# A change to a kernel

A Trainium2 kernel in raw Bass. Each change is traced through the code before it is run; then its result is given, and at the end why.

## The inputs

From the reference program:

~~~python
kernel_name = 'mk_conv_seq_d2_conv_nhwc512_r4_cb8d41'
~~~

The reference program's inputs, by name, type and shape:

~~~text
x: float32 [4, 16, 16, 128]
L0_conv_ln_g: float32 [128]
L0_conv_ln_b: float32 [128]
L0_conv_wq: float32 [128, 128]
L0_conv_bq: float32 [128]
L0_conv_wv: float32 [128, 128]
L0_conv_bv: float32 [128]
L0_conv_dw_w: float32 [128, 1, 7, 7]
L0_conv_dw_b: float32 [128]
L0_conv_pw_w: float32 [2, 128, 1, 1]
L0_conv_mq_w: float32 [128, 128]
L0_conv_mq_b: float32 [128]
L0_conv_mk_w: float32 [128, 128]
L0_conv_mk_b: float32 [128]
L0_conv_mv_w: float32 [128, 128]
L0_conv_mv_b: float32 [128]
L0_conv_mo_w: float32 [128, 128]
L0_conv_mo_b: float32 [128]
L0_conv_mlp_w: float32 [128, 128]
L0_conv_mlp_b: float32 [128]
L1_conv_w1: float32 [2, 8, 16, 16]
L1_conv_b1: float32 [2, 8, 16]
L1_conv_w2: float32 [2, 8, 16, 16]
L1_conv_b2: float32 [2, 8, 16]
~~~

## The kernel

This version passes the check below. Parts that the changes do not touch are left out, as marked.

~~~python
from contextlib import ExitStack
import numpy as np
import concourse.bass as bass
from concourse import mybir
ALU = mybir.AluOpType
ACT = mybir.ActivationFunctionType
F32 = mybir.dt.float32
F32R = mybir.dt.float32r
AX_X = mybir.AxisListType.X
B, H, W, C = 4, 16, 16, 128
P = 128
HEADS, HD = 8, 16
KS, PAD, R = 7, 3, 2
HG = H // R
KEYS = HG * HG
TILES = B * 2
EPS = 1e-5
SPARSITY = 0.01
COORD = 4.0 * 0.5 * (W - 1)
CONST_W = {"ident": P, "wsd": 2 * P, "winv": 2 * P, "cas": P, "center": P, "dist": 2 * KEYS, "lower": 1,
           "vmask": P, "rowsum": 32, "block": 8, "half": 8}
CONST = {}
# ... lines 23 to 26 left out
CONST_N = _at
VECTORS = ["ln_g", "ln_b", "dw_b", "bq", "bv", "mq_b", "mk_b", "mv_b", "b2n", "mo_b", "b1k", "b1n",
           "b2k", "pw0", "pw1"]
VEC = {n: i for i, n in enumerate(VECTORS)}
NTAP = KS * KS
EARLY_N = P + NTAP + len(VECTORS)
WEIGHTS = ["wqT", "mq", "wvT", "mk", "mv", "moT", "mlp"]
LATE = {n: (i * P, (i + 1) * P) for i, n in enumerate(WEIGHTS)}
# ... lines 35 to 39 left out
LATE_N = _at + P
ROWS = ["ln_g", "ln_b", "bq_img", "mlp_b"]
def tile_tokens(par):
    return [(2 * h2 + par, 2 * w2 + half) for half in range(2) for h2 in range(8) for w2 in range(8)]
# ... lines 44 to 57 left out
PAIRS = [len(frequency_pairs(par)[0]) for par in range(2)]
FIXED = [len(frequency_pairs(par)[1]) for par in range(2)]
def constants():
# ... lines 61 to 63 left out
    def cas(n):
        t = np.arange(n)
        a = 2.0 * np.pi * (np.outer(t, t) % n) / n
        return np.cos(a) + np.sin(a)
# ... lines 68 to 91 left out
    which = np.arange(P) // KEYS
    c["vmask"] = (head[None] % 2 == which[:, None]) * 1.0
    c["rowsum"] = c["vmask"][:, :32]
    c["block"] = (head[:, None] == np.arange(8)[None]) * 1.0
    c["half"] = 0.5 * c["block"]
    return np.concatenate([c[n].reshape(P, -1) for n in CONST_W], axis=1).astype(np.float32)
def picks():
    return np.kron(np.eye(HEADS), np.ones(KEYS)).astype(np.float32)
def reach(k):
    outs = [o for o in range(HG) if 0 <= R * o + k - PAD < H]
    return outs[0], len(outs), R * outs[0] + k - PAD
ALL_TAPS = sorted(((kh, kw) for kh in range(KS) for kw in range(KS)),
                  key=lambda t: -reach(t[0])[1] * reach(t[1])[1])
PE_TAPS = [(3, 3)] + [t for t in ALL_TAPS[3:] if t != (3, 3)][-23:]
FB_AT, OB_AT, LIM_AT = 3, 7, 21
OB_PS_AT, FB3_AT = 4, 19
XN_AT = (1, 3, 6, 7)
CENTER_AT = 12
DVE_TAPS = [t for t in ALL_TAPS if t not in PE_TAPS]
MIX_ORDER = [(0, 0, 0), (0, 0, 1), (1, 0, 0), (4, 1, 0), (4, 1, 1), (1, 0, 1), (0, 1, 0), (0, 1, 1),
             (2, 0, 0), (2, 0, 1), (1, 1, 0), (1, 1, 1), (3, 0, 0), (3, 0, 1), (2, 1, 0), (2, 1, 1),
             (3, 1, 0), (3, 1, 1)]
def build(nc, x_tok, x_chan, early, late, rows, const, pick, out):
    with ExitStack() as ctx:
        def sb(name, shape, dt=F32):
            return ctx.enter_context(nc.sbuf_tensor(name, shape, dt))
        def sem(name):
            return ctx.enter_context(nc.semaphore(name))
# ... lines 120 to 144 left out
        acc = sb("acc", [C, 2, HG, HG * B])
        accs = sb("accs", [C, KEYS * B])
# ... lines 147 to 158 left out
        fb = sb("fb", [C, 4])
# ... lines 160 to 162 left out
        m1 = sb("m1", [C, C])
# ... lines 164 to 174 left out
        vbd = sb("vbd", [P, B, C])
        mx = sb("mx", [P, 2, 2, HEADS])
        pt = sb("pt", [P, 2, 4, 2 * P])
        rs = sb("rs", [C, 2, 2 * P])
        at = sb("at", [C, 2, 2, P])
        mxt = sb("mxt", [HEADS, 2, 2 * P], F32R)
        stats2 = sb("stats2", [P, TILES, 6])
        mv2 = sb("mv2", [P, TILES, 2])
# ... lines 183 to 190 left out
        yc = sb("yc", [C, 2, 2, 2, P])
        ys = sb("ys", [C, 2, 2, 2, P])
        yd = sb("yd", [P, 2, 2, 2, C])
        lim = sb("lim", [C, 2])
        fin = sb("fin", [P, TILES, C])
        bank = [ctx.enter_context(nc.psum_tensor(f"bank{i}", [P, 512], F32)) for i in range(8)]
        ps_s = bank[0:2]
        ps_t = bank[2:4]
        ps_av = bank[4]
        ps_out = bank[5]
        ps_mix = bank[6:8]
        av_bank = (ps_av, ps_mix[0])
        out_bank = (ps_out, ps_mix[1], ps_s[0], ps_s[1])
        mix_bank = ((ps_t[0], ps_t[1]), (ps_av, ps_mix[0]))
        def const_ap(name):
            return cs[:, CONST[name][0]:CONST[name][1]]
        def late_ap(name):
            return lw[:, LATE[name][0]:LATE[name][1]]
        def vec(name):
            i = P + NTAP + VEC[name]
            return ew[:, i:i + 1]
        wq = ew[:, 0:P]
        ident, cas = const_ap("ident"), const_ap("cas")
        wsd = const_ap("wsd").rearrange("p (a n) -> p a n", a=2)
        winv = const_ap("winv").rearrange("p (a n) -> p a n", a=2)
        dconst = const_ap("dist").rearrange("p (a n) -> p a n", a=2)
        block8, half8 = const_ap("block"), const_ap("half")
        mo_g = lw[:, LATE["mo"][0]:LATE["mo"][0] + 2 * P]
        wqq, wvk, wvv, wmlp = (fw[:, i, :] for i in range(4))
        w0, w1, wk, wn = (fl[:, i, :] for i in range(4))
        d_x, d_early, d_rows, d_ident, d_const, d_late, d_xc, d_pick, d_out = (
            sem("d_" + n) for n in ("x0", "early", "rows", "ident", "const", "late", "xc", "pick", "out"))
        d_x = [d_x] + [sem(f"d_x{b}") for b in range(1, B)]
        s_ones, s_mhalf, s_spare = sem("s_ones"), sem("s_mhalf"), sem("s_spare")
        s_stats, s_mv, s_var, s_rstd = sem("s_stats"), sem("s_mv"), sem("s_var"), sem("s_rstd")
        s_nmr, s_xn, s_xn1, s_xg, s_xl = sem("s_nmr"), sem("s_xn"), sem("s_xn1"), sem("s_xg"), sem("s_xl")
        s_colsum, s_qbias, s_qps, s_qimg = sem("s_colsum"), sem("s_qbias"), sem("s_qps"), sem("s_qimg")
        s_diag, s_acc, s_accs = sem("s_diag"), [sem("s_acc0"), sem("s_acc1")], sem("s_accs")
        s_convps, s_conv, s_og = sem("s_convps"), sem("s_conv"), sem("s_og")
        s_pwb, s_gmlp, s_bd1, s_ab, s_abd = (sem("s_" + n) for n in ("pwb", "gmlp", "bd1", "ab", "abd"))
        s_fwps, s_fw, s_fbps, s_fb, s_m1 = (sem("s_" + n) for n in ("fwps", "fw", "fbps", "fb", "m1"))
        s_gps, s_g, s_rows, s_flps, s_fl = (sem("s_" + n) for n in ("gps", "g", "rows", "flps", "fl"))
        s_xc, s_lim, s_obps, s_ob, s_fb3ps, s_fb3, s_ksb, s_iw, s_iwl, s_xch, s_xcl, s_qlo, s_klo, s_negid = (sem("s_" + n) for n in ("xc", "lim", "obps", "ob", "fb3ps", "fb3", "ksb", "iw", "iwl", "xch", "xcl", "qlo", "klo", "negid"))
# ... lines 234 to 236 left out
        s_itps, s_it, s_kps, s_kbd0, s_kbd, s_kbr0, s_kbr, s_vps, s_vbd = (
            sem("s_" + n) for n in ("itps", "it", "kps", "kbd0", "kbd", "kbr0", "kbr", "vps", "vbd"))
        s_mxtps, s_mxt = sem("s_mxtps"), sem("s_mxt")
        s_s, s_mx, s_st, s_exp, s_av, s_rs, s_at = (
            sem("s_" + n) for n in ("s", "mx", "st", "exp", "av", "rs", "at"))
# ... lines 242 to 246 left out
        def window(kh, kw):
            oh, nh, ih = reach(kh)
            ow, nw, iw = reach(kw)
            src = q_img[:, ih:ih + R * nh - 1:R, iw % 2, iw // 2:iw // 2 + nw, :].rearrange("c h w b -> c h (w b)")
            return src, slice(oh, oh + nh), slice(B * ow, B * (ow + nw))
        def tap(kh, kw):
            i = P + kh * KS + kw
            return ew[:, i:i + 1]
        block = ctx.enter_context(nc.Block())
        @block.sync
        def _(sp):
            for b in range(B):
                sp.dma_start(xt[:, 2 * b:2 * b + 2, :], x_tok[:, 2 * b:2 * b + 2, :]).then_inc(d_x[b], 16)
            sp.dma_start(rb[:].rearrange("p a n -> p (a n)"), rows.broadcast_to([P, len(ROWS) * C])).then_inc(d_rows, 16)
            sp.dma_start(lw[:, 0:LATE_N], late).then_inc(d_late, 16)
            sp.dma_start(cs[:, P:CONST_N], const[:, P:CONST_N]).then_inc(d_const, 16)
            sp.dma_start(pk[:], pick).then_inc(d_pick, 16)
            sp.dma_start(xc[:], x_chan).then_inc(d_xc, 16)
# ... lines 265 to 271 left out
        def _(pool):
# ... lines 273 to 281 left out
            for g in range(2):
# ... lines 283 to 285 left out
                pool.tensor_tensor(xg[:, t, :], xn[:, t, :], rb[:, 0:1, :].broadcast_to([P, 4, C]),
                                   ALU.mult).then_inc(s_xg, 1)
                pool.wait_ge(s_xg, g + 1)
                pool.tensor_tensor(xl[:, t, :], xg[:, t, :], rb[:, 1:2, :].broadcast_to([P, 4, C]),
                                   ALU.add).then_inc(s_xl, 1)
            pool.wait_ge(d_xc, 16)
            pool.wait_ge(s_ob, 1)
            tiles = [slice(4 * g, 4 * g + 4) for g in range(2)]
            for t in tiles:
                pool.tensor_tensor(xc[:, t, :], xc[:, t, :], ob[:].unsqueeze(1).broadcast_to([C, 4, P]),
                                   ALU.add).then_inc(s_xc, 1)
            pool.wait_ge(d_late, 16)
            for i, name in enumerate(("w2", "w2T")):
                a = lw[:, LATE[name][0]:LATE[name][0] + 16]
                b = lw[:, LATE[name][0] + 16:LATE[name][1]]
                pool.tensor_tensor(ab[:, 2 * i, :], a, b, ALU.add).then_inc(s_ab, 1)
                pool.tensor_tensor(ab[:, 2 * i + 1, :], a, b, ALU.subtract).then_inc(s_ab, 1)
            pool.wait_ge(d_const, 16)
            for i in range(2):
                w = lw[:, LATE["w1"][0] + 16 * i:LATE["w1"][0] + 16 * i + 16]
                pool.tensor_tensor(bd1[:, i], w.unsqueeze(1).broadcast_to([C, 8, 16]),
                                   block8.unsqueeze(2).broadcast_to([C, 8, 16]), ALU.mult).then_inc(s_bd1, 1)
            pool.wait_ge(s_ab, 4)
            for i in range(4):
                pool.tensor_tensor(abd[:, i], ab[:, i, :].unsqueeze(1).broadcast_to([C, 8, 16]),
                                   half8.unsqueeze(2).broadcast_to([C, 8, 16]), ALU.mult).then_inc(s_abd, 1)
            pool.wait_ge(s_abd, 4)
            pool.wait_ge(d_ident, 16)
            pool.tensor_tensor(m1[:], ident, abd[:, 1].rearrange("p a n -> p (a n)"), ALU.add).then_inc(s_m1, 1)
            def low(dst, whole, high, done):
                pool.tensor_tensor(dst, whole, high.bitcast(F32), ALU.subtract).then_inc(done, 1)
# ... lines 317 to 325 left out
            def keys(b):
                pool.tensor_tensor(kbd[:, b], ksb[:, b:b + 1, :].broadcast_to([C, HEADS, KEYS]),
                                   block8.unsqueeze(2).broadcast_to([C, HEADS, KEYS]), ALU.mult).then_inc(s_kbd, 1)
            def keys_low(b):
                pool.wait_ge(s_kbr, b)
                pool.wait_ge(s_kbd, b)
                low(klo[:, b], kbd[:, b], kbr[:, b], s_klo)
# ... lines 333 to 344 left out
        def _(act):
# ... lines 346 to 351 left out
            for n, (kh, kw) in enumerate(PE_TAPS):
                if n in XN_AT:
                    b = XN_AT.index(n)
                    act.wait_ge(s_nmr, b + 1)
                    act.activation(xn[:, 2 * b + 1, :], xt[:, 2 * b + 1, :], ACT.Identity, bias=nmr[:, b:b + 1],
                                   scale=rstd[:, 2 * b + 1:2 * b + 2]).then_inc(s_xn1, 1)
                act.activation(diag[:, n, :], ident, ACT.Copy, scale=tap(kh, kw)).then_inc(s_diag, 1)
            act.wait_ge(d_late, 16)
            act.activation(gmlp[:], late_ap("mlp"), ACT.Copy, scale=vec("ln_g")).then_inc(s_gmlp, 1)
            for k in range(2):
                act.copy(pwb[:, k, :], vec(f"pw{k}").broadcast_to([C, P])).then_inc(s_pwb, 1)
            act.wait_ge(d_pick, 16)
            act.mul(negpick[:], pk[:], -1.0).then_inc(s_negid, 1)
            act.wait_ge(s_fwps, 1)
            act.copy(fw[:], ps_mix[0][:].rearrange("p (a n) -> p a n", a=4)).then_inc(s_fw, 1)
            act.copy(iw[:, C:2 * C], ps_mix[0][:, 3 * P:4 * P]).then_inc(s_iw, 1)
            act.copy(iw[:, 0:C], ident).then_inc(s_iw, 1)
            act.activation(spare[:, 0:1], spare0[:, 0:1], ACT.Gelu)
            for g in range(2):
                act.wait_ge(s_xc, g + 1)
                act.copy(xch[:, 4 * g:4 * g + 4, :], xc[:, 4 * g:4 * g + 4, :]).then_inc(s_xch, 1)
            act.wait_ge(s_conv, 1)
            act.activation(og[:], conv[:].rearrange("c n b -> c b n"), ACT.Gelu, bias=vec("dw_b")).then_inc(s_og, 1)
            for n, k in enumerate((1, 0)):
                act.wait_ge(s_off, n + 1)
                act.activation(th[:, k], ps_t[k][:, 0:256].rearrange("p (b n) -> p b n", b=B),
                               ACT.Tanh).then_inc(s_th, 1)
            for i in range(3):
                act.wait_ge(s_dist, min(i, 1) + 1)
                act.activation(absd[:, i], dist[:, min(i, 1)], ACT.Abs,
                               bias=const_ap("lower") if i == 2 else 0.0).then_inc(s_abs, 1)
            act.wait_ge(s_fb, 1)
            act.wait_ge(s_qhps, 2)
            for dst in (qh, qhr):
                act.activation(dst[:, 2:4], ps_out[:].rearrange("p (b a n) -> p b a n", b=2, a=2), ACT.Identity,
                               bias=fb[:, 0:1]).then_inc(s_qh2, 1)
            act.wait_ge(s_flps, 1)
            act.copy(fl[:], ps_mix[1][:].rearrange("p (a n) -> p a n", a=4)).then_inc(s_fl, 1)
            act.mul(nw1[:], ps_mix[1][:, P:2 * P], -1.0).then_inc(s_fl, 1)
            act.activation(spare[:, 1:2], spare0[:, 0:1], ACT.Exp)
            act.wait_ge(s_gps, 1)
            act.copy(lw[:, LATE_N:LATE_N + P], ps_out[:, 0:P]).then_inc(s_g, 1)
            act.wait_ge(s_kps, 2)
            act.activation(ksb[:], ps_t[1][:, 0:256].rearrange("p (b n) -> p b n", b=B), ACT.Identity,
                           bias=fb[:, 1:2]).then_inc(s_ksb, 1)
            def keys(b):
                act.wait_ge(s_kbd, b)
                act.copy(kbr[:, b], kbd[:, b]).then_inc(s_kbr, 1)
            def exp(b):
                if b >= 2:
                    act.wait_ge(s_av, b - 1)
                for a in range(2):
                    act.wait_ge(s_st, 2 * b + a + 1)
                    act.activation(pt[:, b % 2, 2 * a:2 * a + 2, :],
                                   ps_t[a][:].rearrange("p (i n) -> p i n", i=2), ACT.Exp).then_inc(s_exp, 1)
            def gelu(b):
                act.wait_ge(s_u, 2 * b + 2)
                t = slice(2 * b, 2 * b + 2)
                act.activation(ug[:, t, :], u[:, t, :], ACT.Gelu).then_inc(s_ug, 1)
            def sums(g, par):
                act.wait_ge(s_ctps[par], g + 1)
                act.copy(ct[:, g, par], mix_bank[g][par][:, 0:256].rearrange("p (b n) -> p b n", b=2)
                         ).then_inc(s_ct[par], 1)
            def turned_max(b):
                if b >= 2:
                    act.wait_ge(s_st, 2 * b - 2)
                act.wait_ge(s_mxtps, b + 1)
                act.copy(mxt[:, b % 2], ps_s[0][0:HEADS, 0:2 * P]).then_inc(s_mxt, 1)
            def relus(g, par):
                act.wait_ge(s_tps[par], g + 1)
                src = mix_bank[g][par][:, 256:512].rearrange("p (b n) -> p b n", b=2)
                act.activation(o1k[:, g, par], src, ACT.Relu, bias=vec("b1k")).then_inc(s_o1[par], 1)
                act.activation(o1n[:, g, par], src, ACT.Relu, bias=vec("b1n")).then_inc(s_o1[par], 1)
            def back(g, par):
                act.wait_ge(s_ydps[par], g + 1)
                act.copy(yd[:, g, par], mix_bank[g][par][:, 256:512].rearrange("p (b n) -> p b n", b=2)
                         ).then_inc(s_yd[par], 1)
            keys(1)
            turned_max(0)
            exp(0)
# ... lines 432 to 456 left out
        def _(dve):
            def statistics(b):
                dve.wait_ge(d_x[b], 16)
                for i in (2 * b, 2 * b + 1):
                    dve.bn_stats(stats[:, i, :], xt[:, i, :]).then_inc(s_stats, 1)
                for i in (2 * b, 2 * b + 1):
                    dve.wait_ge(s_stats, i + 1)
                    dve.bn_aggr(mv[:, i, :], stats[:, i, :]).then_inc(s_mv, 1)
                dve.wait_ge(s_mv, 2 * b + 2)
                dve.tensor_scalar(vareps[:, 2 * b:2 * b + 2], mv[:, 2 * b:2 * b + 2, 1], EPS, None,
                                  ALU.add).then_inc(s_var, 1)
            def normalise(b):
                i = 2 * b
                dve.wait_ge(s_rstd, b + 1)
                dve.scalar_tensor_tensor(out=nmr[:, b:b + 1], in0=mv[:, i + 1, 0:1], scalar=-1.0,
                                         in1=rstd[:, i + 1:i + 2], op0=ALU.mult, op1=ALU.mult).then_inc(s_nmr, 1)
                dve.tensor_scalar(xn[:, i, :], xt[:, i, :], mv[:, i, 0:1], rstd[:, i:i + 1],
                                  ALU.subtract, ALU.mult).then_inc(s_xn, 1)
            statistics(0)
            statistics(1)
# ... lines 477 to 482 left out
            dve.wait_ge(d_early, 16)
            dve.scalar_tensor_tensor(out=qbias[:], in0=ps_t[0][:, 0:P], scalar=vec("ln_b"),
                                     in1=rb[:, 2, :], op0=ALU.mult, op1=ALU.add).then_inc(s_qbias, 1)
            normalise(2)
            normalise(3)
            dve.wait_ge(s_qbias, 1)
            for g in range(2):
                dve.wait_ge(s_qps, g + 1)
                for a in range(2):
                    dve.scalar_tensor_tensor(
                        out=q_img[:, 8 * a:8 * a + 8, :, :, 2 * g:2 * g + 2].rearrange("c h p w b -> c b (h p w)"),
                        in0=ps_s[g][:].rearrange("c (b a n) -> c a b n", b=2, a=2)[:, a], scalar=vec("ln_g"),
                        in1=qbias[:].unsqueeze(1).broadcast_to([C, 2, P]),
                        op0=ALU.mult, op1=ALU.add).then_inc(s_qimg, 1)
            dve.wait_ge(s_qimg, 4)
            taps = [0, 0]
            for n, (kh, kw) in enumerate(DVE_TAPS):
                src, oh, ow = window(kh, kw)
                last = n == len(DVE_TAPS) - 1
                a = 0 if last else (len(DVE_TAPS) - n) % 2
                if n == FB_AT:
                    dve.wait_ge(s_fbps, 1)
                    i = P + NTAP + VEC["mq_b"]
                    dve.tensor_tensor(fb[:, 0:3], ps_mix[1][:, 0:3], ew[:, i:i + 3], ALU.add).then_inc(s_fb, 1)
                if n == OB_AT:
                    dve.wait_ge(s_obps, 1)
                    dve.tensor_tensor(ob[:], ps_mix[1][:, 0:1], vec("mo_b"), ALU.add).then_inc(s_ob, 1)
                if n == LIM_AT:
                    dve.wait_ge(s_fb3ps, 1)
                    dve.tensor_tensor(fb[:, 3:4], ps_mix[1][:, 0:1], vec("b2n"), ALU.add).then_inc(s_fb3, 1)
                if n == LIM_AT + 1:
                    dve.wait_ge(s_fb3, 1)
                    dve.tensor_scalar(lim[:, 0:1], fb[:, 3:4], -1.0, -SPARSITY, ALU.mult, ALU.add).then_inc(s_lim, 1)
                    dve.tensor_scalar(lim[:, 1:2], fb[:, 3:4], -1.0, SPARSITY, ALU.mult, ALU.add).then_inc(s_lim, 1)
                if last:
                    dve.wait_ge(s_convps, 1)
                    dve.wait_ge(s_acc[1], taps[1])
                    dve.tensor_tensor(accs[:], ps_t[1][:, 0:256], acc[:, 1].rearrange("c h w -> c (h w)"),
                                      ALU.add).then_inc(s_accs, 1)
                dst = acc[:, a, oh, ow]
                if n < 2:
                    dve.tensor_scalar(dst, src, tap(kh, kw), None, ALU.mult).then_inc(s_acc[a], 1)
                else:
                    dve.wait_ge(s_acc[a], taps[a])
                    dve.scalar_tensor_tensor(out=dst, in0=src, scalar=tap(kh, kw), in1=dst, op0=ALU.mult,
                                             op1=ALU.add).then_inc(s_acc[a], 1)
                taps[a] += 1
            dve.wait_ge(s_accs, 1)
            dve.wait_ge(s_acc[0], taps[0])
            dve.tensor_tensor(conv[:].rearrange("c n b -> c (n b)"), acc[:, 0].rearrange("c h w -> c (h w)"),
                              accs[:], ALU.add).then_inc(s_conv, 1)
            dve.wait_ge(s_qhps, 1)
            for dst in (qh, qhr):
                dve.tensor_scalar(dst[:, 0:2], ps_av[:].rearrange("p (b a n) -> p b a n", b=2, a=2), fb[:, 0:1], None,
                                  ALU.add).then_inc(s_qh, 1)
            for i, k in enumerate((1, 0)):
                dve.wait_ge(s_th, i + 1)
                dve.scalar_tensor_tensor(out=dist[:, i], in0=th[:, k], scalar=COORD,
                                         in1=dconst[:, i:i + 1, :].broadcast_to([P, B, KEYS]),
                                         op0=ALU.mult, op1=ALU.add).then_inc(s_dist, 1)
            for i in range(3):
                dve.wait_ge(s_abs, i + 1)
                dve.tensor_scalar(hat[:, i], absd[:, i], -1.0, 0.0, ALU.add, ALU.min).then_inc(s_hat, 1)
            for i in range(2):
                dve.wait_ge(s_hat, i + 2)
                dve.tensor_tensor(wt[:, i], hat[:, 0], hat[:, 1 + i], ALU.mult).then_inc(s_wt, 1)
            dve.wait_ge(s_itps, 1)
            dve.tensor_copy(it[:, :, 0, :], ps_mix[0][:, 0:256].rearrange("p (b n) -> p b n", b=B)).then_inc(s_it, 1)
            dve.wait_ge(s_it, 1)
            dve.tensor_copy(it[:, :, 1, :], it[:, :, 0, :]).then_inc(s_it, 1)
            def row_max(b):
                if b >= 2:
                    dve.wait_ge(s_mxtps, b - 1)
                for q in range(2):
                    dve.wait_ge(s_s, 2 * b + q + 1)
                    dve.tensor_reduce(mx[:, b % 2, q], ps_s[q][:].rearrange("p (i n) -> p i n", n=KEYS),
                                      AX_X, ALU.max).then_inc(s_mx, 1)
            def divide(b):
                dve.wait_ge(s_av, b + 1)
                if b >= 2:
                    dve.wait_ge(s_at, b - 1)
                    dve.wait_ge(s_out, b - 1)
                dve.reciprocal(rs[:, b % 2], av_bank[b % 2][:, 256:512]).then_inc(s_rs, 1)
                dve.wait_ge(s_rs, b + 1)
                dve.tensor_tensor(at[:, b % 2].rearrange("c a n -> c (a n)"), av_bank[b % 2][:, 0:256],
                                  rs[:, b % 2], ALU.mult).then_inc(s_at, 1)
            def keys(dst, b, done):
                dve.scalar_tensor_tensor(out=dst[:, b], in0=ps_av[:, KEYS * b:KEYS * b + KEYS].unsqueeze(1)
                                         .broadcast_to([C, HEADS, KEYS]), scalar=fb[:, 1:2],
                                         in1=block8.unsqueeze(2).broadcast_to([C, HEADS, KEYS]), op0=ALU.add,
                                         op1=ALU.mult).then_inc(done, 1)
            dve.wait_ge(s_kps, 1)
            keys(kbr, 0, s_kbr0)
            keys(kbd, 0, s_kbd0)
            row_max(0)
            dve.wait_ge(s_gps, 1)
            dve.wait_ge(s_g, 1)
            dve.tensor_tensor(mlp_row[:], ps_out[:, P:2 * P], rb[:, 3, :], ALU.add).then_inc(s_rows, 1)
            dve.wait_ge(s_vps, 1)
            dve.tensor_tensor(vbd[:], ps_mix[1][:].rearrange("p (b n) -> p b n", b=B),
                              const_ap("vmask").unsqueeze(1).broadcast_to([P, B, C]), ALU.mult).then_inc(s_vbd, 1)
            def z(b, i=None):
                a = out_bank[b][:].rearrange("p (i n) -> p i n", i=2)[:, :, 0:C]
                return a if i is None else a[:, i, :]
            def moments(b):
                t = slice(2 * b, 2 * b + 2)
                dve.wait_ge(s_out, b + 1)
                for i in range(2):
                    dve.bn_stats(stats2[:, 2 * b + i, :], z(b, i)).then_inc(s_stats2, 1)
                for i in (2 * b, 2 * b + 1):
                    dve.wait_ge(s_stats2, i + 1)
                    dve.bn_aggr(mv2[:, i, :], stats2[:, i, :]).then_inc(s_mv2, 1)
                dve.wait_ge(s_mv2, 2 * b + 2)
                dve.tensor_scalar(vareps2[:, t], mv2[:, t, 1], EPS, None, ALU.add).then_inc(s_var2, 1)
            def mlp_in(b):
                dve.wait_ge(s_rstd2, b + 1)
                for i in range(2):
                    dve.scalar_tensor_tensor(out=u[:, 2 * b + i, :], in0=out_bank[b][:, 256 * i + C:256 * i + 2 * C],
                                             scalar=rstd2[:, 2 * b + i:2 * b + i + 1], in1=mlp_row[:],
                                             op0=ALU.mult, op1=ALU.add).then_inc(s_u, 1)
            def block_out(b):
                t = slice(2 * b, 2 * b + 2)
                dve.wait_ge(s_ug, b + 1)
                dve.tensor_tensor(x1[:, t, :], ug[:, t, :], z(b), ALU.add).then_inc(s_x1, 1)
            def threshold(g, par):
                y = mix_bank[g][par][:, 0:256].rearrange("p (b n) -> p b n", b=2)
                dve.wait_ge(s_yps[par], g + 1)
                dve.tensor_scalar(yc[:, g, par], y, lim[:, 0:1], lim[:, 1:2], ALU.max, ALU.min
                                  ).then_inc(s_yc[par], 1)
                dve.wait_ge(s_yc[par], g + 1)
                dve.tensor_tensor(ys[:, g, par], y, yc[:, g, par], ALU.subtract).then_inc(s_ys[par], 1)
            def finish(g, par):
                dve.wait_ge(s_fps[par], g + 1)
                t = slice(4 * g + par, 4 * g + par + 3, 2)
                dve.tensor_tensor(fin[:, t, :], mix_bank[g][par][:, 0:256].rearrange("p (b n) -> p b n", b=2),
                                  x1[:, t, :], ALU.add).then_inc(s_fin[par], 1)
            dve.wait_ge(s_lim, 2)
            dve.wait_ge(s_rows, 1)
            row_max(1)
# ... lines 622 to 648 left out
        def _(pe):
            def mm(o, lhsT, rhs, start=True, stop=True):
                return pe.matmul(o, lhsT, rhs, start=start, stop=stop, skip_group_check=True)
            def warm(bank_, n):
                for _ in range(n):
                    mm(bank_[:, 0:P], ones[:], ones[:])
            pe.wait_ge(s_ones, 1)
            warm(ps_out, 6)
            pe.wait_ge(d_early, 16)
            mm(ps_t[0][:, 0:P], ones[:], wq).then_inc(s_colsum, 1)
            warm(ps_out, 6)
            for g in range(2):
                for i in range(4):
                    pe.wait_ge((s_xn, s_xn1)[i % 2], 2 * g + i // 2 + 1)
                    last = mm(ps_s[g][:, P * i:P * i + P], xn[:, 4 * g + i, :], wq, start=(i == 0))
                last.then_inc(s_qps, 1)
            pe.wait_ge(d_late, 16)
            pe.wait_ge(d_const, 16)
            mm(ps_mix[0][:, 0:P], late_ap("wqT"), late_ap("mq"))
            mm(ps_mix[0][:, P:2 * P], late_ap("wvT"), late_ap("mk"), start=False)
            mm(ps_mix[0][:, 2 * P:3 * P], late_ap("wvT"), late_ap("mv"), start=False)
            mm(ps_mix[1][:, 0:1], late_ap("mq"), vec("bq"))
            mm(ps_mix[1][:, 1:2], late_ap("mk"), vec("bv"), start=False)
            mm(ps_mix[1][:, 2:3], late_ap("mv"), vec("bv"), start=False).then_inc(s_fbps, 1)
            pe.wait_ge(s_qimg, 4)
            cps = ps_t[1][:, 0:256].rearrange("c (h w) -> c h w", h=HG)
            for n, (kh, kw) in enumerate(PE_TAPS):
                src, oh, ow = window(kh, kw)
                if n == CENTER_AT:
                    pe.wait_ge(s_gmlp, 1)
                    mm(ps_mix[0][:, 3 * P:4 * P], const_ap("center"), gmlp[:], start=False).then_inc(s_fwps, 1)
                if n == OB_PS_AT:
                    pe.wait_ge(s_fb, 1)
                    mm(ps_mix[1][:, 0:1], late_ap("mo"), fb[:, 2:3]).then_inc(s_obps, 1)
                if n == FB3_AT:
                    pe.wait_ge(s_ob, 1)
                    pe.wait_ge(s_m1, 1)
                    mm(ps_mix[1][:, 0:1], m1[:], vec("b2k")).then_inc(s_fb3ps, 1)
                pe.wait_ge(s_diag, n + 1)
                last = mm(cps[:, oh, ow], diag[:, n, :], src, start=(n == 0), stop=(n == len(PE_TAPS) - 1))
            last.then_inc(s_convps, 1)
            pe.wait_ge(s_fw, 1)
            def queries(g):
                pe.wait_ge(s_xl, g + 1)
                for i in range(4):
                    o = (ps_av, ps_out)[g][:, 256 * (i // 2):256 * (i // 2) + 256]
                    last = mm(o.rearrange("p (a m) -> p a m", a=2)[:, :, 64 * (i % 2):64 * (i % 2) + 64], wqq,
                              xl[:, 4 * g + i, :].rearrange("p (h a w) -> p a h w", a=2, w=8), start=(i == 0))
                last.then_inc(s_qhps, 1)
            queries(0)
            pe.wait_ge(s_pwb, 2)
            pe.wait_ge(s_qbias, 1)
            pe.wait_ge(s_og, 1)
            for k in (1, 0):
                mm(ps_t[k][:, 0:256], pwb[:, k, :], og[:].rearrange("c b n -> c (b n)")).then_inc(s_off, 1)
            queries(1)
            pe.wait_ge(s_bd1, 2)
            pe.wait_ge(s_abd, 4)
            pe.wait_ge(s_fb3, 1)
            for i in range(2):
                mm(ps_mix[1][:, P * i:P * i + P], cas, bd1[:, i].rearrange("p a n -> p (a n)"), start=(i == 0))
            at_, bt_ = (abd[:, i].rearrange("p a n -> p (a n)") for i in (2, 3))
            mm(ps_mix[1][:, 2 * P:3 * P], at_, m1[:], start=False)
            mm(ps_mix[1][:, 3 * P:4 * P], bt_, m1[:], start=False, stop=False)
            mm(ps_mix[1][:, 3 * P:4 * P], at_, ident, start=False).then_inc(s_flps, 1)
            warm(ps_s[0], 3)
            pe.wait_ge(s_wt, 2)
            for b in range(B):
                for i in range(2):
                    for c in range(2):
                        last = pe.matmul(ps_mix[0][KEYS * c:KEYS * c + KEYS, KEYS * b:KEYS * b + KEYS],
                                         wt[:, i, b, :], xt[:, 2 * b + i, c:C:2], start=(b == 0 and i == 0),
                                         stop=(i == 1), skip_group_check=True, tile_position=(0, KEYS * c))
            last.then_inc(s_itps, 1)
            pe.wait_ge(s_qh2, 2)
            mm(ps_out[:, 0:P], late_ap("moT"), wmlp)
            mm(ps_out[:, P:2 * P], vec("ln_b").broadcast_to([C, P]), late_ap("mlp"), start=False).then_inc(s_gps, 1)
            pe.wait_ge(s_it, 1)
            pe.wait_ge(s_qh, 2)
            for bank_ in (ps_av, ps_t[1]):
                mm(bank_[:, 0:256], wvk, it[:, :, 0, :]).then_inc(s_kps, 1)
            pe.wait_ge(s_it, 2)
            pe.wait_ge(s_fl, 2)
            for b in range(B):
                last = mm(ps_mix[1][:, P * b:P * b + P], it[:, b].rearrange("c i n -> c (i n)"), wvv,
                          start=(b == 0))
            last.then_inc(s_vps, 1)
            warm(ps_s[0], 1)
            def scores_q(b):
                pe.wait_ge(*((s_kbr, b) if b else (s_kbr0, 1)))
                if b == 2:
                    pe.wait_ge(s_qh2, 2)
                if b >= 1:
                    pe.wait_ge(s_mxt, b)
                for q in range(2):
                    mm(ps_s[q][:], qhr[:, b, q, :], kbr[:, b].rearrange("c i n -> c (i n)")).then_inc(s_s, 1)
            def scores_k(b, a):
                def product(i, k, q, start=False):
                    h = 4 * a + 2 * i
                    mm(ps_t[a][:, 256 * i:256 * i + 256], k[:, b, h:h + 2].rearrange("c i n -> c (i n)"),
                       q[:, b].rearrange("c a n -> c (a n)"), start=start, stop=False)
                if b == 0:
                    pe.wait_ge(s_kbd0, 1)
                    if a == 1:
                        pe.wait_ge(s_ksb, 1)
                    for i in range(2):
                        product(i, kbd, qh, start=(i == 0))
                    return
                pe.wait_ge(s_qlo, b // 2 + 1)
                pe.wait_ge(s_exp, 2 * b - 1 + a)
                for i in range(2):
                    product(i, kbr, qhr, start=(i == 0))
                    product(i, kbr, qlo)
                pe.wait_ge(s_klo, b)
                for i in range(2):
                    product(i, klo, qhr)
            def turn_max(b):
                pe.wait_ge(s_mx, 2 * b + 2)
                for q in range(2):
                    last = pe.transpose(ps_s[0][0:HEADS, P * q:P * q + P], mx[:, b % 2, q], ident)
                last.then_inc(s_mxtps, 1)
            def shift(b):
                if b == 0:
                    pe.wait_ge(s_negid, 1)
                pe.wait_ge(s_mxt, b + 1)
                for a in range(2):
                    for i in range(2):
                        n = P * (2 * a + i)
                        last = mm(ps_t[a][:, 256 * i:256 * i + 256], negpick[:, n:n + P], mxt[:, b % 2], start=False)
                    last.then_inc(s_st, 1)
            def values(b):
                if b == 0:
                    pe.wait_ge(s_vbd, 1)
                    pe.wait_ge(s_kbd0, 1)
                elif b >= 2:
                    pe.wait_ge(s_at, b - 1)
                pe.wait_ge(s_exp, 2 * b + 2)
                for o, rhs in ((0, None), (256, const_ap("rowsum"))):
                    for i in range(4):
                        lhsT = rhs if rhs is not None else vbd[:, b, 32 * i:32 * i + 32]
                        last = pe.matmul(av_bank[b % 2][32 * i:32 * i + 32, o:o + 256], lhsT, pt[:, b % 2, i, :],
                                         start=(o == 0), stop=True, skip_group_check=True,
                                         tile_position=(0, 32 * i))
                last.then_inc(s_av, 1)
            def residual(b):
                pe.wait_ge(s_xcl, b // 2 + 1)
                if b == 0:
                    pe.wait_ge(s_g, 1)
                    pe.wait_ge(s_rows, 1)
                    pe.wait_ge(s_iwl, 1)
                elif b == 1:
                    pe.wait_ge(s_vbd, 1)
                else:
                    pe.wait_ge(s_mxt, 4)
                for par in range(2):
                    t, o = 2 * b + par, out_bank[b][:, 256 * par:256 * par + 256]
                    mm(o, xch[:, t, :], iw[:, 0:2 * C], start=(par == 0), stop=False)
                    mm(o[:, C:2 * C], xch[:, t, :], iw[:, 2 * C:3 * C], start=False, stop=False)
                    mm(o, xcl[:, t, :], iw[:, 0:2 * C], start=False, stop=False)
            def project(b):
                pe.wait_ge(s_at, b + 1)
                for par in range(2):
                    last = mm(out_bank[b][:, 256 * par:256 * par + 256], at[:, b % 2, par], mo_g, start=False)
                last.then_inc(s_out, 1)
            def sums(g, par):
                if g == 0:
                    pe.wait_ge(s_exp, 8)
                else:
                    pe.wait_ge(s_at, 3 + par)
                for b in range(2):
                    pe.wait_ge(s_x1, 2 * g + b + 1)
                    last = mm(mix_bank[g][par][:, P * b:P * b + P], x1[:, 4 * g + 2 * b + par, :], wsd[:, par, :],
                              start=(b == 0))
                last.then_inc(s_ctps[par], 1)
            def layer1(g, par):
                pe.wait_ge(s_ct[par], g + 1)
                na, nf = PAIRS[par], FIXED[par]
                o = mix_bank[g][par][:, 256:512].rearrange("p (b n) -> p b n", b=2)
                src = ct[:, g, par]
                mm(o[:, :, 0:na + nf], w0, src[:, :, 0:na + nf], start=True, stop=False)
                mm(o[:, :, na + nf:P], w0, src[:, :, 0:na], start=False, stop=False)
                mm(o[:, :, 0:na], w1, src[:, :, na + nf:P], start=False)
                mm(o[:, :, na + nf:P], nw1[:], src[:, :, na + nf:P], start=False).then_inc(s_tps[par], 1)
            def layer2(g, par):
                na, nf = PAIRS[par], FIXED[par]
                o = mix_bank[g][par][:, 0:256].rearrange("p (b n) -> p b n", b=2)
                pe.wait_ge(s_o1[par], 2 * g + 2)
                mm(o, wk, o1k[:, g, par], start=True, stop=False)
                src = o1n[:, g, par]
                if nf:
                    mm(o[:, :, na:na + nf], wn, src[:, :, na:na + nf], start=False)
                mm(o[:, :, 0:na], wn, src[:, :, na + nf:P], start=False)
                mm(o[:, :, na + nf:P], wn, src[:, :, 0:na], start=False).then_inc(s_yps[par], 1)
            def back_c(g, par):
                pe.wait_ge(s_ys[par], g + 1)
                for b in range(2):
                    last = mm(mix_bank[g][par][:, 256 + P * b:256 + P * b + P], ys[:, g, par, b, :], cas,
                              start=(b == 0))
                last.then_inc(s_ydps[par], 1)
            def back_w(g, par):
                pe.wait_ge(s_yd[par], g + 1)
                mm(mix_bank[g][par][:, 0:256], winv[:, par, :], yd[:, g, par].rearrange("p b n -> p (b n)")
                   ).then_inc(s_fps[par], 1)
            scores_q(0)
            scores_k(0, 0)
            turn_max(0)
            scores_k(0, 1)
            for b in range(3):
                shift(b)
                scores_q(b + 1)
                if b == 0:
                    residual(0)
                else:
                    values(b - 1)
                if b == 2:
                    project(0)
                scores_k(b + 1, 0)
                turn_max(b + 1)
                scores_k(b + 1, 1)
            shift(3)
            values(2)
            residual(1)
            project(1)
            values(3)
            residual(2)
            residual(3)
            project(2)
            project(3)
            sums(0, 0)
            sums(0, 1)
            for step, g, par in MIX_ORDER:
                (layer1, layer2, back_c, back_w, sums)[step](g, par)
def lay_out(x, i):
# ... lines 882 to 886 left out
    vecs = {"ln_g": i["L0_conv_ln_g"], "ln_b": i["L0_conv_ln_b"], "dw_b": i["L0_conv_dw_b"],
            "bq": i["L0_conv_bq"], "bv": i["L0_conv_bv"], "mq_b": i["L0_conv_mq_b"],
            "mk_b": i["L0_conv_mk_b"], "mv_b": i["L0_conv_mv_b"], "mo_b": i["L0_conv_mo_b"],
            "mlp_b": i["L0_conv_mlp_b"],
            "b1k": i["L1_conv_b1"][0], "b1n": i["L1_conv_b1"][1], "b2k": i["L1_conv_b2"][0],
            "b2n": i["L1_conv_b2"][1], "pw0": i["L0_conv_pw_w"][0], "pw1": i["L0_conv_pw_w"][1]}
    vecs = {n: np.asarray(v).reshape(C) for n, v in vecs.items()}
    image = lambda a: a.reshape(*a.shape[:-1], 8, 8, 2).swapaxes(-1, -2).reshape(a.shape)
# ... lines 895 to 906 left out
def kernel(**inputs):
    import concourse.bacc as bacc
    from concourse.bass_utils import run_bass_kernel_spmd as run
    inputs = {n: np.asarray(v) for n, v in inputs.items()}
    arrays = lay_out(inputs["x"], inputs)
    nc = bacc.Bacc("TRN2", target_bir_lowering=False, num_devices=1)
    args = [nc.dram_tensor(f"in_{n}", a.shape, F32, kind="ExternalInput").ap() for n, a in arrays.items()]
    out = nc.dram_tensor("out_tiles", (P, TILES, C), F32, kind="ExternalOutput").ap()
    build(nc, *args, out)
    r = run(nc, [{f"in_{n}": a for n, a in arrays.items()}], core_ids=[0])
    o = np.asarray(r.results[0]["out_tiles"]).reshape(2, 8, 8, B, 2, C)
    return np.ascontiguousarray(o.transpose(3, 1, 4, 2, 0, 5).reshape(B, H, W, C))
~~~

## The check

Each version is built for the chip and then run in the instruction-level simulator with its race detector on. The run must end, and the outputs must be finite and agree with the reference within bounds. A version can fail by a data race, a semaphore race, a deadlock, NaN or inf, wrong values, a read of memory that it has not written, or a refusal by the build. The simulator fills memory that was never written with NaN and refuses most reads of bytes that still belong to an earlier tile.

## Change 1, to the kernel above

~~~diff
--- before.py
+++ after.py
@@ -103,8 +103,8 @@
 ALL_TAPS = sorted(((kh, kw) for kh in range(KS) for kw in range(KS)),
                   key=lambda t: -reach(t[0])[1] * reach(t[1])[1])
 PE_TAPS = [(3, 3)] + [t for t in ALL_TAPS[3:] if t != (3, 3)][-23:]
-FB_AT, OB_AT, LIM_AT = 3, 7, 21
-OB_PS_AT, FB3_AT = 4, 19
+FB_AT, OB_AT = 4, 8
+OB_PS_AT = 5
 XN_AT = (1, 3, 6, 7)
 CENTER_AT = 12
 DVE_TAPS = [t for t in ALL_TAPS if t not in PE_TAPS]
@@ -200,6 +200,7 @@
         ps_out = bank[5]
         ps_mix = bank[6:8]
         av_bank = (ps_av, ps_mix[0])
+        ps_turn = ps_mix[1]
         out_bank = (ps_out, ps_mix[1], ps_s[0], ps_s[1])
         mix_bank = ((ps_t[0], ps_t[1]), (ps_av, ps_mix[0]))
         def const_ap(name):
@@ -416,7 +417,7 @@
                 if b >= 2:
                     act.wait_ge(s_st, 2 * b - 2)
                 act.wait_ge(s_mxtps, b + 1)
-                act.copy(mxt[:, b % 2], ps_s[0][0:HEADS, 0:2 * P]).then_inc(s_mxt, 1)
+                act.copy(mxt[:, b % 2], ps_turn[0:HEADS, 0:2 * P]).then_inc(s_mxt, 1)
             def relus(g, par):
                 act.wait_ge(s_tps[par], g + 1)
                 src = mix_bank[g][par][:, 256:512].rearrange("p (b n) -> p b n", b=2)
@@ -507,18 +508,6 @@
                 if n == OB_AT:
                     dve.wait_ge(s_obps, 1)
                     dve.tensor_tensor(ob[:], ps_mix[1][:, 0:1], vec("mo_b"), ALU.add).then_inc(s_ob, 1)
-                if n == LIM_AT:
-                    dve.wait_ge(s_fb3ps, 1)
-                    dve.tensor_tensor(fb[:, 3:4], ps_mix[1][:, 0:1], vec("b2n"), ALU.add).then_inc(s_fb3, 1)
-                if n == LIM_AT + 1:
-                    dve.wait_ge(s_fb3, 1)
-                    dve.tensor_scalar(lim[:, 0:1], fb[:, 3:4], -1.0, -SPARSITY, ALU.mult, ALU.add).then_inc(s_lim, 1)
-                    dve.tensor_scalar(lim[:, 1:2], fb[:, 3:4], -1.0, SPARSITY, ALU.mult, ALU.add).then_inc(s_lim, 1)
-                if last:
-                    dve.wait_ge(s_convps, 1)
-                    dve.wait_ge(s_acc[1], taps[1])
-                    dve.tensor_tensor(accs[:], ps_t[1][:, 0:256], acc[:, 1].rearrange("c h w -> c (h w)"),
-                                      ALU.add).then_inc(s_accs, 1)
                 dst = acc[:, a, oh, ow]
                 if n < 2:
                     dve.tensor_scalar(dst, src, tap(kh, kw), None, ALU.mult).then_inc(s_acc[a], 1)
@@ -531,6 +520,11 @@
             dve.wait_ge(s_acc[0], taps[0])
             dve.tensor_tensor(conv[:].rearrange("c n b -> c (n b)"), acc[:, 0].rearrange("c h w -> c (h w)"),
                               accs[:], ALU.add).then_inc(s_conv, 1)
+            dve.wait_ge(s_fb3ps, 1)
+            dve.tensor_tensor(fb[:, 3:4], ps_mix[1][:, 0:1], vec("b2n"), ALU.add).then_inc(s_fb3, 1)
+            dve.wait_ge(s_fb3, 1)
+            dve.tensor_scalar(lim[:, 0:1], fb[:, 3:4], -1.0, -SPARSITY, ALU.mult, ALU.add).then_inc(s_lim, 1)
+            dve.tensor_scalar(lim[:, 1:2], fb[:, 3:4], -1.0, SPARSITY, ALU.mult, ALU.add).then_inc(s_lim, 1)
             dve.wait_ge(s_qhps, 1)
             for dst in (qh, qhr):
                 dve.tensor_scalar(dst[:, 0:2], ps_av[:].rearrange("p (b a n) -> p b a n", b=2, a=2), fb[:, 0:1], None,
@@ -574,13 +568,13 @@
             dve.wait_ge(s_kps, 1)
             keys(kbr, 0, s_kbr0)
             keys(kbd, 0, s_kbd0)
+            dve.wait_ge(s_vps, 1)
+            dve.tensor_tensor(vbd[:], ps_mix[1][:].rearrange("p (b n) -> p b n", b=B),
+                              const_ap("vmask").unsqueeze(1).broadcast_to([P, B, C]), ALU.mult).then_inc(s_vbd, 1)
             row_max(0)
             dve.wait_ge(s_gps, 1)
             dve.wait_ge(s_g, 1)
             dve.tensor_tensor(mlp_row[:], ps_out[:, P:2 * P], rb[:, 3, :], ALU.add).then_inc(s_rows, 1)
-            dve.wait_ge(s_vps, 1)
-            dve.tensor_tensor(vbd[:], ps_mix[1][:].rearrange("p (b n) -> p b n", b=B),
-                              const_ap("vmask").unsqueeze(1).broadcast_to([P, B, C]), ALU.mult).then_inc(s_vbd, 1)
             def z(b, i=None):
                 a = out_bank[b][:].rearrange("p (i n) -> p i n", i=2)[:, :, 0:C]
                 return a if i is None else a[:, i, :]
@@ -663,7 +657,6 @@
                     last = mm(ps_s[g][:, P * i:P * i + P], xn[:, 4 * g + i, :], wq, start=(i == 0))
                 last.then_inc(s_qps, 1)
             pe.wait_ge(d_late, 16)
-            pe.wait_ge(d_const, 16)
             mm(ps_mix[0][:, 0:P], late_ap("wqT"), late_ap("mq"))
             mm(ps_mix[0][:, P:2 * P], late_ap("wvT"), late_ap("mk"), start=False)
             mm(ps_mix[0][:, 2 * P:3 * P], late_ap("wvT"), late_ap("mv"), start=False)
@@ -676,14 +669,11 @@
                 src, oh, ow = window(kh, kw)
                 if n == CENTER_AT:
                     pe.wait_ge(s_gmlp, 1)
+                    pe.wait_ge(d_const, 16)
                     mm(ps_mix[0][:, 3 * P:4 * P], const_ap("center"), gmlp[:], start=False).then_inc(s_fwps, 1)
                 if n == OB_PS_AT:
                     pe.wait_ge(s_fb, 1)
                     mm(ps_mix[1][:, 0:1], late_ap("mo"), fb[:, 2:3]).then_inc(s_obps, 1)
-                if n == FB3_AT:
-                    pe.wait_ge(s_ob, 1)
-                    pe.wait_ge(s_m1, 1)
-                    mm(ps_mix[1][:, 0:1], m1[:], vec("b2k")).then_inc(s_fb3ps, 1)
                 pe.wait_ge(s_diag, n + 1)
                 last = mm(cps[:, oh, ow], diag[:, n, :], src, start=(n == 0), stop=(n == len(PE_TAPS) - 1))
             last.then_inc(s_convps, 1)
@@ -696,6 +686,9 @@
                               xl[:, 4 * g + i, :].rearrange("p (h a w) -> p a h w", a=2, w=8), start=(i == 0))
                 last.then_inc(s_qhps, 1)
             queries(0)
+            pe.wait_ge(s_ob, 1)
+            pe.wait_ge(s_m1, 1)
+            mm(ps_mix[1][:, 0:1], m1[:], vec("b2k")).then_inc(s_fb3ps, 1)
             pe.wait_ge(s_pwb, 2)
             pe.wait_ge(s_qbias, 1)
             pe.wait_ge(s_og, 1)
@@ -739,7 +732,7 @@
                 if b == 2:
                     pe.wait_ge(s_qh2, 2)
                 if b >= 1:
-                    pe.wait_ge(s_mxt, b)
+                    pe.wait_ge(s_mx, 2 * b)
                 for q in range(2):
                     mm(ps_s[q][:], qhr[:, b, q, :], kbr[:, b].rearrange("c i n -> c (i n)")).then_inc(s_s, 1)
             def scores_k(b, a):
@@ -764,8 +757,12 @@
                     product(i, klo, qhr)
             def turn_max(b):
                 pe.wait_ge(s_mx, 2 * b + 2)
+                if b == 0:
+                    pe.wait_ge(s_vbd, 1)
+                else:
+                    pe.wait_ge(s_mxt, b)
                 for q in range(2):
-                    last = pe.transpose(ps_s[0][0:HEADS, P * q:P * q + P], mx[:, b % 2, q], ident)
+                    last = pe.transpose(ps_turn[0:HEADS, P * q:P * q + P], mx[:, b % 2, q], ident)
                 last.then_inc(s_mxtps, 1)
             def shift(b):
                 if b == 0:
@@ -797,9 +794,9 @@
                     pe.wait_ge(s_rows, 1)
                     pe.wait_ge(s_iwl, 1)
                 elif b == 1:
-                    pe.wait_ge(s_vbd, 1)
+                    pe.wait_ge(s_mxt, 4)
                 else:
-                    pe.wait_ge(s_mxt, 4)
+                    pe.wait_ge(s_mx, 8)
                 for par in range(2):
                     t, o = 2 * b + par, out_bank[b][:, 256 * par:256 * par + 256]
                     mm(o, xch[:, t, :], iw[:, 0:2 * C], start=(par == 0), stop=False)
@@ -852,10 +849,10 @@
             scores_q(0)
             scores_k(0, 0)
             turn_max(0)
+            scores_q(1)
             scores_k(0, 1)
             for b in range(3):
                 shift(b)
-                scores_q(b + 1)
                 if b == 0:
                     residual(0)
                 else:
@@ -864,6 +861,8 @@
                     project(0)
                 scores_k(b + 1, 0)
                 turn_max(b + 1)
+                if b < 2:
+                    scores_q(b + 2)
                 scores_k(b + 1, 1)
             shift(3)
             values(2)
~~~

### Trace

1. The hunks in order.
   - Constants: `FB_AT, OB_AT` become 4, 8 and `OB_PS_AT` becomes 5. `LIM_AT` and `FB3_AT` go.
   - `ps_turn = ps_mix[1]` (bank 7) is added. ACT `turned_max` reads it instead of `ps_s[0]`.
   - DVE tap loop: the two LIM blocks and the `if last:` block go. The latter held waits on `s_convps` and `s_acc[1]`, the write of `accs` and the increment of `s_accs`.
   - DVE after `conv`: the fb3/lim block is added.
   - DVE: the `vbd` product moves before `row_max(0)`.
   - PE: the `d_const` wait moves to `CENTER_AT`. The fb3 matmul moves after `queries(0)`.
   - PE `scores_q` waits `s_mx >= 2*b` in place of `s_mxt >= b`.
   - PE `turn_max` gains waits on `s_vbd` or `s_mxt` and writes `ps_turn`.
   - PE `residual`: b=1 waits `s_mxt >= 4`, b=2 and 3 wait `s_mx >= 8`.
   - PE main order: `scores_q(1)` comes after `turn_max(0)`, and `scores_q(b + 2)` after `turn_max(b + 1)`.

2. Tap constants. `PE_TAPS` has 1 + 23 = 24 entries, so `DVE_TAPS` has 49 - 24 = 25, n = 0..24. `FB_AT` 4 and `OB_AT` 8 are reached, and `OB_PS_AT` 5 is below 24. At DVE n=4, `s_fbps` comes from PE before its tap loop. PE n=5 waits `s_fb`, then issues the mo product, and DVE n=8 waits `s_obps`. No cycle here. Are `LIM_AT` or `FB3_AT` still read in printed code? Their only uses are in the removed blocks, so no name error arises.

3. The removed `if last:` block. At n=24 the old code waited `s_convps >= 1` and `s_acc[1] >= taps[1]`, then ran `dve.tensor_tensor(accs[:], ps_t[1][:, 0:256], acc[:, 1]...)` with `.then_inc(s_accs, 1)`. Is this block put back elsewhere? The added DVE lines after `conv` write `fb[:, 3:4]`, `lim[:, 0:1]` and `lim[:, 1:2]`, and increment `s_fb3` and `s_lim`. None writes `accs` or increments `s_accs`. The PE and ACT additions do not either.

4. Does the wait on it survive? After the loop the kernel has `dve.wait_ge(s_accs, 1)`, then `dve.wait_ge(s_acc[0], taps[0])`, then the `conv` add that reads `accs[:]`. The hunk beginning at old line 531 starts with the `s_acc[0]` wait as context. Counting back from there, old line 530 is the `s_accs` wait, between hunks and therefore unchanged. The offset agrees: +1 from the earlier hunks and -12 from the removed block give -11, and 531 becomes 520. No hidden addition fits in that gap.

5. Could another engine supply the increment? In the printed code `s_accs` occurs in its creation, in the removed increment and in this wait. Parts of the pool and act programs are left out, but the diff does not alter them. The old value 1 was provided by the removed add, whose result `conv` consumes. The printed lines leave no producer.

6. The state when DVE gets there. After 25 taps, the split between the two accumulators is n=0 in a=1, n=1 in a=0, alternating, with the last forced to 0. The per-accumulator waits use `taps[a]` and are met by DVE's own increments. DVE then stops at `s_accs >= 1` with the value 0. It never issues `conv` or `s_conv`.

7. Consequences. ACT reaches `act.wait_ge(s_conv, 1)` and stays there, so `s_og` stays 0. PE completes its taps and `queries(0)`, passes `s_ob` and `s_m1`, issues the fb3 product, passes `s_pwb` and `s_qbias`, and stops at `pe.wait_ge(s_og, 1)`. DVE's wait on `s_fb3ps` is never reached. Nothing downstream can produce an output, and `d_out` cannot be served with results. The stop does not depend on the schedule.

8. Is something earlier wrong? The PE matmuls before the tap loop read `late_ap` and `vec` only, covered by `d_late` and `d_early`. The center product has `pe.wait_ge(d_const, 16)` before it. The moved fb3 matmul writes `ps_mix[1][:, 0:1]`, whose last reader was the `ob` add; `pe.wait_ge(s_ob, 1)` orders that. `m1` is covered by `s_m1`, which pool raises after `s_abd` and `d_ident`, both independent of DVE's stop. The Trainium skill's PSUM page says engines must be kept apart by bank and quadrant. On bank 7 up to this point each PE write follows the semaphore of DVE's previous read, as in mo after `s_fb` and fb3 after `s_ob`. Nothing fails before the stop.

9. The remaining places, as if the stop were absent.
   - `turn_max(0)` writes bank 7 after `s_vbd`, which DVE raises after reading the V product. DVE's `vbd` needs `s_vps`, issued by PE before `scores_q(0)`, so there is no cycle.
   - `turn_max(b)` for b = 1..3 waits `s_mxt >= b`, so ACT has copied the previous turn.
   - `scores_q(1)` overwrites `ps_s` after `s_mx >= 2`, when both reductions of `row_max(0)` are done. For b=3 the count is 6, again both reductions of b=2.
   - `residual(1)` starts bank 7 after `s_mxt >= 4`, when the last turn is copied. `residual(2)` takes `ps_s[0]` after `s_mx >= 8`, the last reduction.
   - `scores_q(2)` now precedes `scores_k(1, 1)` and needs `s_kbr >= 2`. The place of ACT's `keys(2)` is left out, so nothing is concluded there.

10. Weighing. The fault in steps 3 to 7 is certain on every schedule: a wait on a semaphore whose only visible increment was removed together with the write of `accs`. It comes before any use of the new turn bank. The unwritten `accs` would be read if the wait were gone, but the wait comes first and is never met. The forecast is a hang, with DVE at `s_accs`, ACT at `s_conv` and PE at `s_og`.

Verdict before the run: it deadlocks (chance of passing: 2 in 100).

### Result

The version deadlocked.

~~~text
DeadlockException: Deadlock detected!
simulate(): machine quiescent with 39 timeline(s) still parked — deadlock:
  core 0 I-122: parked on SemWait { wait: SyncWait { sync_type: semaphore, id: 165, ant_name: Some("s_qh"), wait_mode: sem_ge_imm, wait_value: Some(2), wait_reg: None }, receive_overhead_ns: 35 }
  core 0 I-202: parked on SemWait { wait: SyncWait { sync_type: semaphore, id: 133, ant_name: Some("s_conv"), wait_mode: sem_ge_imm, wait_value: Some(1), wait_reg: None }, receive_overhead_ns: 8 }
  core 0 I-410: parked on SemWait { wait: SyncWait { sync_type: semaphore, id: 131, ant_name: Some("s_accs"), wait_mode: sem_ge_imm, wait_value: Some(1), wait_reg: None }, receive_overhead_ns: 11 }
[cut]
~~~

## Trying a fix

Step 3 found it: the `if last:` block went and nothing replaced it. The cut message parks I-410 on `s_accs` >= 1 and I-202 on `s_conv` >= 1, as steps 6 and 7 have them. The repair must supply the write of `accs` with its waits and increment.

~~~diff
--- before.py
+++ after.py
@@ -509,4 +509,9 @@
                     dve.wait_ge(s_obps, 1)
                     dve.tensor_tensor(ob[:], ps_mix[1][:, 0:1], vec("mo_b"), ALU.add).then_inc(s_ob, 1)
+                if last:
+                    dve.wait_ge(s_convps, 1)
+                    dve.wait_ge(s_acc[1], taps[1])
+                    dve.tensor_tensor(accs[:], ps_t[1][:, 0:256], acc[:, 1].rearrange("c h w -> c (h w)"),
+                                      ALU.add).then_inc(s_accs, 1)
                 dst = acc[:, a, oh, ow]
                 if n < 2:
~~~

The add waits for the last PE tap and for all taps of `acc[:, 1]`; PE's taps need only `s_fb` from this loop, raised at n=4, so no cycle arises. `conv`, `s_og` and the fb3 product then follow. The remaining risk is what the stop hid: `scores_q(2)` needs `s_kbr` >= 2 before `shift(1)`, and ACT's `keys(2)` is left out. It likely precedes `exp(1)`, so a pass is expected. Chance of passing: 85 in 100.

The patched version passed the check.

The run confirms that the restored block ends the deadlock and that nothing it hid fails the check; the patched version was not run on a chip. The patch cures the fault and gives up only the block's removal. The block could also stand after the loop, before `dve.wait_ge(s_accs, 1)`. "the fb3 product then follow" is false: PE issues it before its `s_og` wait. The order of ACT's `keys(2)` was a guess at left-out lines.

## Why change 1 failed

The deciding rule comes from the code and the message: a wait needs an increment that is still issued. Before the change the add into `accs` gave that increment inside the `if last:` block, ahead of the wait in DVE's own program. A chip would hang too (not run). The Trainium skill's page on debugging hangs names an unsatisfiable semaphore wait as a usual kernel-level cause.

The trace in hindsight. The forecast was right, and by the true cause. Steps 3 to 5 decided it.

Step 8 is false in "The PE matmuls before the tap loop read `late_ap` and `vec` only": earlier ones read `ones`, `wq` and `xn`, guarded by `s_ones`, `d_early` and `s_xn`/`s_xn1`. The words hold only for the six after `pe.wait_ge(d_late, 16)`.

Step 9 left `s_kbr >= 2` open because ACT's `keys(2)` is left out. The patched version keeps that order and passes, so no deadlock arises there in the simulator. Step 5 relied on left-out pool and act lines holding no increment; the message confirms that `s_accs` is never met.

To carry over. When a change removes or moves blocks, list every semaphore increment and buffer write in each removed block. Check that each one whose wait or read remains is issued again elsewhere.
